# A change to a kernel

A Trainium2 kernel in raw Bass. Each change is traced through the code before it is run; then its result is given, and at the end why.

## The inputs

From the reference program:

~~~python
kernel_name = 'mk_gnn_resnorm_d2_gnn_r8_a703b8'
_drawn_inputs = setup_inputs
~~~

## The kernel

This version passes the check below. Parts that the changes do not touch are left out, as marked.

~~~python
import concourse.bass as bass
from concourse import mybir
from contextlib import ExitStack
import numpy as np
fp32 = mybir.dt.float32
bf16 = mybir.dt.bfloat16
i32 = mybir.dt.int32
ALU = mybir.AluOpType
ACT = mybir.ActivationFunctionType
AX = mybir.AxisListType
P = 128
N_NODES = 6250
N_EDGES = 200000
GROUPS = 8
Q = GROUPS // 4
TILES = 1568
STEPS = TILES // GROUPS
SLOTS = P * TILES
NODE_TILES = 50
NODE_ROWS = NODE_TILES * P
PAD_NODE = NODE_ROWS - 1
ROUND = 32
HI, LO = 32, 64
# ... lines 24 to 29 left out
MASK_TILES = EP // MASK_PARTS
# ... lines 31 to 40 left out
SPANC = TILES // SPANS
# ... lines 42 to 52 left out
class Grouping:
    def __init__(self, name, shift, by_tile):
        self.name, self.shift, self.by_tile = name, shift, by_tile
        self.width = 1 << shift
        self.buckets = -(-N_NODES // self.width)
        self.step = SPAN // self.width
        self.tiles = -(-N_EDGES // P)
        self.tile_cols = -(-(self.tiles + ROUND) // P)
        most = self.tiles + self.buckets // self.step if by_tile else self.buckets + N_EDGES // P
        self.visits = -(-most // ROUND) * ROUND
        self.cols = -(-self.visits // P)
class Rank:
    pass
class Stage:
    pass
# ... lines 68 to 74 stand in the diff
    def sem(n):
        return nc.alloc_semaphore(name=f"{stage}{g.name}_{n}")
    R.digits = beside.digits if beside else sb("digits", [P, 2, TILES], bf16)
# ... lines 78 to 84 stand in the diff
    R.s_row = sb("s_row", [P, g.buckets])
    R.ds_row = sb("ds_row", [P, row])
    R.mask = sb("mask", [P, row])
    R.junk = sb("junk", [P, row])
    R.ones = sb("ones", [P, row])
    R.vtab = sb("vtab", [P, 4, g.cols])
    R.vtab_i = sb("vtab_i", [P, g.cols], i32)
    if not counts_only:
        R.digit_i = beside.digit_i if beside else sb("digit_i", [P, TILES], i32)
# ... lines 94 to 103 stand in the diff
        R.last_row = sb("last_row", [P, row + 1])
        R.steps_i = sb("steps_i", [P, row], i32)
    R.s_onehot_ready = sem("onehot_ready")
    R.s_onehot_counted = sem("onehot_counted")
    R.s_counted = sem("counted")
    R.s_sums_ready = sem("sums_ready")
    R.s_sums_done = sem("sums_done")
    R.s_hi_t_ps = sem("hi_t_ps")
    R.s_hi_t_ready = sem("hi_t_ready")
    R.s_eq_ps = sem("eq_ps")
    R.s_earlier_ready = sem("earlier_ready")
    R.s_hist_ps = sem("hist_ps")
    R.s_count_ready = sem("count_ready")
    R.s_rank_ps = sem("rank_ps")
    R.s_rank_read = sem("rank_read")
    R.s_dve = sem("dve")
    R.s_digits = sem("digits")
    R.s_tables_ready = sem("tables_ready")
    R.s_tables_out = sem("tables_out")
    R.s_rows_in = sem("rows_in")
    R.s_visits_ready = sem("visits_ready")
    R.s_visits_out = sem("visits_out")
    return R
def rank_digits(nc, dve, g, R, node, digit_i, s_digits):
# ... lines 128 to 131 left out
    nc.vector.tensor_scalar(digit_i, node[:, :], g.shift, LO - 1, ALU.logical_shift_right, ALU.bitwise_and).then_inc(s_digits, 1)
# ... lines 133 to 143 left out
def rank_counts(nc, R, par, start, stop):
    for q in range(Q):
        hi, lo = (tile[:, par, 4 * q:4 * q + 4, :].rearrange("p g k -> p (g k)") for tile in (R.onehot_hi, R.onehot_lo))
        last = nc.tensor.matmul(R.ps_h[:, q, :, :], hi, lo, start=start and q == 0, stop=stop and q == Q - 1)
    return last
def rank_vector(nc, dve, g, R, C, node, s_node, rounds, counting=True, placing=True):
# ... lines 150 to 166 left out
    small = R.small
# ... lines 168 to 182 left out
    nc.vector.tensor_copy(small[:, 8, 1:2], small[:, 7, LO - 1:LO]).then_inc(R.s_sums_ready, 1)
# ... lines 184 to 198 left out
    def places():
# ... lines 200 to 203 left out
        def place(step, par):
            base = step * per_step + first
            dve.wait_ge(R.s_hist_ps, step + 1)
            nc.vector.tensor_tensor(R.fresh[:, :, :, :], R.ps_h[:, :, :, :], own, ALU.mult).then_inc(R.s_dve, 1)
            dve.wait_ge(R.s_rank_ps, step + 1)
            nc.vector.tensor_tensor(R.picked[:, :, :], R.ps_g[:, :, :], R.onehot_lo[:, par, :, :], ALU.mult).then_inc(R.s_dve, 1)
            dve.wait_ge(R.s_dve, base + 1)
            nc.vector.tensor_tensor(R.count[:, :, :, :], R.count[:, :, :, :], R.fresh[:, :, :, :], ALU.add).then_inc(R.s_count_ready, 1)
            dve.wait_ge(R.s_dve, base + 2)
            nc.vector.tensor_reduce(R.pos_f[:, bass.ds(step * GROUPS, GROUPS)], R.picked[:, :, :], AX.X, ALU.add).then_inc(R.s_rank_read, 1)
# ... lines 214 to 281 left out
def rank_tensor(nc, pe, g, R, C, counting=True, placing=True):
# ... lines 283 to 298 left out
    nc.tensor.matmul(R.ps_s[:, LO:2 * LO], C["groups_before"], R.small[:, 0, :], start=True, stop=True).then_inc(R.s_sums_done, 1)
    pe.wait_ge(R.s_sums_ready, 2)
    nc.tensor.matmul(R.ps_s[:, 2 * LO:2 * LO + 2], C["digits_before"], R.small[:, 8, 0:2], start=True, stop=True).then_inc(R.s_sums_done, 1)
    def step(s, par, first):
# ... lines 303 to 308 left out
        if not first:
            pe.wait_ge(R.s_earlier_ready, s * Q)
# ... lines 311 to 323 left out
        for slot in range(GROUPS):
            b, q = slot // Q, slot % Q
            if slot % 4 == 0:
                pe.wait_ge(R.s_earlier_ready, s * Q + slot // 4 + 1)
# ... lines 328 to 338 left out
def rank_scalar(nc, act, g, R, C, D, placing=True):
    def step(s, first):
# ... lines 341 to 345 left out
        for b in range(Q):
            act.wait_ge(R.s_eq_ps, s * Q + b + 1)
            nc.scalar.activation(R.earlier[:, 4 * b:4 * b + 4, :].rearrange("p (b q) n -> p b q n", q=Q), R.ps_eq[:, 2 * b:2 * b + 2, 0:Q, :], ACT.Relu).then_inc(R.s_earlier_ready, 1)
# ... lines 349 to 356 left out
    def tables():
        act.wait_ge(R.s_tables_ready, 1)
        if g.by_tile:
            tiles = P * g.tile_cols
            act.dma_start(D["s"].rearrange("(h l) -> h l", l=LO), R.small[0:HI, 9, :]).then_inc(R.s_tables_out, 16)
# ... lines 362 to 367 left out
        else:
            act.dma_start(D["vb"].rearrange("(h l) -> h l", l=LO), R.small[0:HI, 10, :]).then_inc(R.s_tables_out, 16)
            act.dma_start(D["s"].rearrange("(h l) -> h l", l=LO), R.small[0:HI, 11, :]).then_inc(R.s_tables_out, 16)
# ... lines 371 to 374 left out
        act.dma_start(D["bucket"].rearrange("(p c) -> p c", c=g.cols), R.vtab[:, 2, :]).then_inc(R.s_visits_out, 16)
        act.dma_start(D["start"].rearrange("(p c) -> p c", c=g.cols), R.vtab_i[:, :]).then_inc(R.s_visits_out, 16)
# ... lines 377 to 380 left out
def rank_constants(groupings):
    k = np.arange(P)
    gp, hi = k // 32, k % 32
    out = {
        "iota": np.tile(np.arange(P, dtype=np.float32), (P, 1)),
        "ident": np.eye(P, dtype=np.float32),
        "not_earlier": np.tile(-(k[:, None] >= k[None, :]).astype(np.float32), (1, Q)),
        "own_group": np.repeat(gp[:, None] == np.arange(4)[None, :], LO, axis=1).astype(np.float32),
        "all_groups": (hi[:, None] == hi[None, :]).astype(np.float32),
        "groups_before": ((hi[:, None] == hi[None, :]) & (gp[:, None] < gp[None, :])).astype(np.float32),
        "digits_before": ((gp[:, None] == gp[None, :]) & (hi[:, None] < hi[None, :])).astype(np.float32),
# ... lines 392 to 400 left out
    for g in groupings:
        out["visit_" + g.name] = np.arange(P * g.cols, dtype=np.float32).reshape(P, g.cols)
        if g.by_tile:
            out["tile_end"] = (np.arange(P * g.tile_cols, dtype=np.float32) * P + (P - 1)).reshape(P, g.tile_cols)
    return out
# ... lines 406 to 414 stand in the diff
        self.s_begun = s_begun
        self.s_staged = nc.alloc_semaphore(name=f"{name}_staged")
def load_attributes(engine, S, parts, t, r, size=CHUNK):
    for dram, at in parts:
        engine.dma_start(S.stage[:, r, 0:size, at:at + dram.shape[2]], dram[:, bass.ds((t * 2 + r) * size, size), :]).then_inc(S.s_in[r], 16)
def load_all_attributes(sp, S, parts):
    for r in range(2):
        load_attributes(sp, S, parts, 0, r)
    with sp.Fori(1, CHUNKS // 2) as t:
        for r in range(2):
            sp.wait_ge(S.s_out[r], t * (16 * CHUNK))
            load_attributes(sp, S, parts, t, r)
def scatter_records(nc, pool, S, n_parts, src, dst, R, out):
    def chunk(t, r, first):
        c = t * 2 + r
        if not first:
            pool.wait_ge(S.s_out[r], t * (16 * CHUNK))
        pool.wait_ge(R.s_rank_read, c * 2 + 2)
        pool.sem_inc(S.s_begun, 1)
        at = bass.ds(c * CHUNK, CHUNK)
        nc.gpsimd.tensor_copy(S.stage[:, r, 0:CHUNK, S.width - 2].bitcast(i32), src[:, at]).then_inc(S.s_staged, 1)
        nc.gpsimd.tensor_copy(S.stage[:, r, 0:CHUNK, S.width - 1].bitcast(i32), dst[:, at]).then_inc(S.s_staged, 1)
        nc.gpsimd.tensor_copy(S.place[:, r, :], R.pos_f[:, at]).then_inc(S.s_staged, 1)
        pool.wait_ge(S.s_in[r], (t + 1) * (16 * n_parts))
        pool.wait_ge(S.s_staged, c * 3 + 3)
        pool.sem_inc(S.s_begun, 1)
# ... lines 441 to 448 left out
    for r in range(2):
        pool.wait_ge(S.s_out[r], 16 * CHUNK * (CHUNKS // 2))
def load_rank_constants(nc, ctx, sem, A, ident, ident16, iota, first, stage=""):
    G0, G1 = A["groupings"]
    def sb(n, s, d=fp32):
        return ctx.enter_context(nc.sbuf_tensor(stage + n, s, d))
# ... lines 455 to 470 left out
    def make(dve):
# ... lines 472 to 476 left out
        nc.vector.tensor_copy(iota16[:, :], iota[:, 0:LO]).then_inc(s_made, 1)
    made = {"iota": iota16, "ident16": ident16[:, :], **{n: t[:, :] for n, t in sums.items()}, **{"visit_" + n: t for n, t in visit_no.items()}}
    return (made, load, make) if first else ({**made, "own_group": own_group[:, :, :], "not_earlier": not_earlier[:, :], "tile_end": tile_end}, load, make)
def gnn_kernel(nc, A, out, scratch):
    D0 = 160
    NS, NV = 64, 32
    VG = 4
    G0, G1 = A["groupings"]
    REC0, REC1 = 34, 22
# ... lines 486 to 493 left out
    with outer:
        def sb_in(ctx, stage=""):
            return lambda n, s, d=fp32: ctx.enter_context(nc.sbuf_tensor(stage + n, s, d))
        def ps_in(ctx, stage=""):
            return lambda n, s, d=fp32: ctx.enter_context(nc.psum_tensor(stage + n, s, d))
        def sem_in(ctx, stage=""):
            return lambda n: ctx.enter_context(nc.semaphore(stage + n))
        sb = sb_in(outer)
# ... lines 502 to 504 left out
        s_begun = sem_in(outer)("begun")
# ... lines 506 to 524 left out
        with nc.cleanup_on_exit(), ExitStack() as ctx:
            sb, ps = sb_in(ctx), ps_in(ctx)
            def sem(n):
                return nc.alloc_semaphore(name=n)
            C, load_constants, make_constants = load_rank_constants(nc, ctx, sem, A, ident, ident16, iota, True)
            rel_row = sb("rel_row", [P, 2, EP * P], mybir.dt.uint8)
            pos_f = sb("pos_f", [P, TILES])
# ... lines 532 to 546 left out
            stage = sb("stage", [P, 2, EP, MSG])
# ... lines 548 to 566 left out
            with ExitStack() as pro:
                sb, ps = sb_in(pro), ps_in(pro)
                FULL, REST = TILES // P, TILES % P
# ... lines 570 to 582 left out
                one = sb("one", [P, 1])
                all_ones = sb("all_ones", [P, P])
                before = sb("before", [P, P])
# ... lines 586 to 589 left out
                small = sb("small", [P, 8, SRC_BUCKETS])
# ... lines 591 to 604 left out
                s_small, s_sums_ps, s_ends = (sem(n) for n in ("small", "sums_ps", "ends"))
                s_off, s_eq, s_run, s_took = (sem(n) for n in ("off", "eq", "run", "took"))
                s_end_ps, s_end, s_past, s_group_ps, s_group = (sem(n) for n in ("end_ps", "end", "past", "group_ps", "group"))
                with nc.Block() as block:
                    @block.sync
                    def _(sp):
                        flat_dst, flat_src = (A[n].rearrange("p t -> (p t)") for n in ("dst", "src"))
                        for tile, flat, s in ((src_t, flat_src, s_src_t), (dst_t, flat_dst, s_dst_t)):
# ... lines 613 to 616 left out
                            sp.dma_start(tile[0:REST, FULL, :], flat[FULL * P * P:].rearrange("(p e) -> p e", e=P)).then_inc(s, 16)
                        sp.dma_start(before[:, :], A["before"]).then_inc(s_made, 16)
                        sp.dma_start(pos_f[:, TILES - PAD_TILES:], A["pad_place"]).then_inc(s_made, 16)
# ... lines 620 to 647 left out
                    def _(dve):
# ... lines 649 to 651 left out
                        nc.vector.memset(one[:, :], 1.0).then_inc(s_made, 16)
                        nc.vector.memset(all_ones[:, :], 1.0).then_inc(s_made, 16)
                        nc.vector.memset(pos_f[:, 0:TILES - PAD_TILES], 0.0).then_inc(s_made, 16)
                        nc.vector.memset(neg_at[:, TILES:], 0.0).then_inc(s_made, 16)
# ... lines 656 to 675 left out
                        nc.vector.tensor_scalar(base_f[:, :], first_f[:, :, 0], float(NODE_ROWS - P), None, ALU.min).then_inc(s_base, 1)
# ... lines 677 to 702 left out
                        def count(u):
# ... lines 704 to 708 left out
                        def take(u):
# ... lines 710 to 712 left out
                            nc.vector.copy_predicated(pos_f[:, 0:SPANC], bits[:, u, :], ps_x[:, u % 4, 0:SPANC]).then_inc(s_took, 1)
# ... lines 714 to 739 left out
                    def _(act):
                        act.wait_ge(s_bucket_ps, 1)
                        nc.scalar.copy(bucket[:, :], ps_x[:, :, :].rearrange("p a b -> p (a b)")[:, 0:TILES]).then_inc(s_bucket, 1)
# ... lines 743 to 756 left out
                        nc.scalar.copy(loc[:, :], ps_x[:, :, :].rearrange("p a b -> p (a b)")[:, 0:TILES]).then_inc(s_local, 1)
# ... lines 758 to 761 left out
                        act.dma_start(rel_rows[FULL * P:, :], rel_u8[0:REST, FULL, :]).then_inc(s_rows_out, 16)
# ... lines 763 to 772 left out
                    def _(pe):
# ... lines 774 to 777 left out
                        for b in range(BLOCKS):
                            cols, rows = rows_of(bucket_t, b)
# ... lines 780 to 791 left out
                        for b in range(BLOCKS):
                            cols, rows = rows_of(local_t, b)
# ... lines 794 to 808 left out
            with ExitStack() as main:
                sb, ps = sb_in(main), ps_in(main)
                xt = sb("xt", [P, P])
# ... lines 812 to 859 left out
                with nc.Block(no_gpsimd_drain=True) as block:
# ... lines 861 to 916 left out
                    def _(dve):
# ... lines 918 to 924 left out
                        def places(t, at, key, fresh, s, lo, hi):
                            def count(i):
# ... lines 927 to 937 left out
                            def take(i):
# ... lines 939 to 941 left out
                                dve.sem_inc(s_begun, 1)
                                nc.vector.copy_predicated(found[:, :], bits[:, i, :], ps_run[:, i % 2, :]).then_inc(s_took, 1)
                                nc.vector.tensor_copy(next_place[:, bass.ds(key + i, 1)], ps_run[:, i % 2, SPANC - 1:SPANC]).then_inc(s_next, 1)
                            cols = slice(SPANC, 2 * SPANC) if at is None else bass.ds(at, SPANC)
                            if fresh and lo == 0:
# ... lines 947 to 951 left out
                                else:
                                    dve.wait_ge(s_fresh, s + 1)
                                    dve.sem_inc(s_begun, 1)
# ... lines 955 to 959 left out
                            if hi == UNITS:
                                dve.wait_ge(s_took, t * UNITS + UNITS)
                                dve.sem_inc(s_begun, 1)
                                nc.vector.tensor_copy(pos_f[:, cols], found[:, :]).then_inc(s_kept, 1)
                        def masks(t, r, first=False):
# ... lines 965 to 974 left out
                            for part in range(MASK_PARTS):
                                cols = slice(part * MASK_TILES * P, (part + 1) * MASK_TILES * P)
# ... lines 977 to 1077 left out
                    def _(act):
                        def turn_xt():
                            nc.scalar.copy(xt[:, :].rearrange("p (q n) -> p q n", q=4), ps_xt.rearrange("p (n q) -> p q n", q=4)).then_inc(s_ev, 1)
# ... lines 1081 to 1100 left out
                        def find(t, r, at, key):
                            units = unit_parts(r)
                            cols = slice(SPANC, 2 * SPANC) if at is None else bass.ds(at, SPANC)
                            if at is not None or r:
                                act.wait_ge(s_eq, t * 2 + r)
                                act.sem_inc(s_begun, 1)
                            for i in units:
                                nc.scalar.activation(off[:, i - units.start, :], bucket[:, cols], ACT.Abs, bias=iota[:, bass.ds(key + i, 1)], scale=-1.0).then_inc(s_off, 1)
# ... lines 1109 to 1111 left out
                            act.sem_inc(s_begun, 1)
# ... lines 1113 to 1120 left out
                        def epoch(t, r, counted, first=False, last=False, span=None):
# ... lines 1122 to 1127 left out
                            nc.scalar.copy(place[:, r, :], pos_f[:, bass.ds(n * EP, EP)]).then_inc(s_place, 1)
# ... lines 1129 to 1171 left out
                    def _(pe):
# ... lines 1173 to 1183 left out
                        def step_a(n):
# ... lines 1185 to 1187 left out
                            product(ps_y[2], 0, XY, W12, xt, w_xy).then_inc(s_y, 1)
# ... lines 1189 to 1250 left out
                                last.then_inc(s_quad_ps, 1)
                        pe.wait_ge(s_flat_q, 5)
# ... lines 1253 to 1261 stand in the diff
        wu1_b = node_sb("wu1_b", [NV, D0])
        wu0_a = node_sb("wu0_a", [P, D0])
        wc_a = node_sb("wc_a", [P, D0])
        w_rest = node_sb("w_rest", [REST, D0])
        wn_a = node_sb("wn_a", [P, 2, P])
        wn_b = node_sb("wn_b", [P, 2, NV])
        factor1 = node_sb("factor1", [P, 2])
        s_wzero, s_w1, s_scaled, s_wc_ps, s_wc = (node_sem(n) for n in ("wzero", "w1", "scaled", "wc_ps", "wc"))
        def ranks(ctx, sem):
            sb, ps = sb_in(ctx, "any_"), ps_in(ctx, "any_")
# ... lines 1272 to 1285 stand in the diff
                sp.dma_start(src[:, :], A["src"]).then_inc(s_src, 16)
                sp.dma_start(dst[:, :], A["dst"]).then_inc(s_dst, 16)
                load_all_attributes(sp, S0, parts0)
                load_all_attributes(sp, S1, parts1)
            stage.sync = sync
            def vector(dve):
                rank_vector(nc, dve, G0, R0, C, src, s_src, rounds_i[0:1, 0:1])
                rank_vector(nc, dve, G1, R1, C, dst, s_dst, rounds_i[0:1, 1:2])
            stage.vector = vector
            def tensor(pe):
                rank_tensor(nc, pe, G0, R0, C)
                rank_tensor(nc, pe, G1, R1, C)
            stage.tensor = tensor
            def scalar(act):
                rank_scalar(nc, act, G0, R0, C, scratch["tables0"])
                rank_scalar(nc, act, G1, R1, C, scratch["tables1"])
            stage.scalar = scalar
            def gpsimd(pool):
                pool.wait_ge(s_src, 16)
                pool.wait_ge(s_dst, 16)
                scatter_records(nc, pool, S0, 1, src, dst, R0, rec0)
                scatter_records(nc, pool, S1, 2, src, dst, R1, rec1)
            stage.gpsimd = gpsimd
            return stage
        def buckets(ctx, sem):
# ... lines 1311 to 1316 stand in the diff
            w_ez = sb("w_ez", [P, 4, NV])
            w_nz = sb("w_nz", [P, 4, P])
            factor = sb("factor", [P, 4])
            vis_start = sb("vis_start", [1, P * G0.cols], i32)
# ... lines 1321 to 1323 left out
            picked = sb("picked", [P, BATCHES0, BATCH0])
            in_bucket = sb("in_bucket", [P, 1])
            rel2 = sb("rel2", [P, BATCHES0])
            rec = sb("rec", [P, RING, VG, REC0])
            xg = sb("xg", [P, RING, VG, D0])
            rel = sb("rel", [P, 2, VG])
# ... lines 1330 to 1336 stand in the diff
            begun = sb("begun", [1, 8])
            ps_a = ps("ps_a", [P, 2, VG, 8 * 32])
# ... lines 1339 to 1347 left out
            s_za, s_zb = sem("za"), sem("zb")
# ... lines 1349 to 1354 left out
            FREE = {"z": RING, "za": 2, "zb": 2, "o_ps": 2, "o": 1, "win": 1, "acc": 2}
            def load_records(engine, visits, t, i):
                n = t * RING + i
                engine.wait_ge(s_z, n + 1)
                engine.sem_inc(s_begun, 1)
# ... lines 1360 to 1363 left out
            def sync(sp):
# ... lines 1365 to 1392 left out
                sp.sem_inc(s_begun, 1)
            stage.sync = sync
            def gpsimd(pool):
# ... lines 1396 to 1398 left out
                def group(t, i):
# ... lines 1400 to 1402 left out
                    pool.sem_inc(s_begun, 1)
                    for v in range(VG):
                        nc.gpsimd.indirect_dma_start(out=xg[:, i, v, :], out_offset=None, in_=A["x"],
                                                     in_offset=bass.IndirectOffsetOnAxis(ap=rec[:, i, v, REC0 - 1:REC0].bitcast(i32), axis=0)).then_inc(s_xg[i // 2], 16)
# ... lines 1407 to 1410 left out
                pool.sem_inc(s_begun, 1)
            stage.gpsimd = gpsimd
            def vector(dve):
# ... lines 1414 to 1431 left out
                def products(t, h, g):
# ... lines 1433 to 1437 left out
                    nc.vector.tensor_tensor(rel[:, g % 2, :], rec[:, i, :, REC0 - 2].bitcast(i32), first_node[:, bass.ds(n * VG, VG)], ALU.subtract).then_inc(s_dve, 1)
# ... lines 1439 to 1446 left out
                def add_window(k):
# ... lines 1448 to 1452 left out
                    nc.vector.tensor_tensor(acc_b[:, at], acc_b[:, at], ps_w[0:NV + 1, 1, :], ALU.add).then_inc(s_acc, 1)
# ... lines 1454 to 1472 left out
                nc.vector.memset(acc_b[:, :], 0.0).then_inc(s_acc, 1)
# ... lines 1474 to 1476 left out
                with dve.Fori(1, ROUNDS0) as t:
                    with dve.If(t < rounds):
                        for h in range(2):
                            batch(t, h)
                    with dve.If(t == rounds - 1):
# ... lines 1482 to 1487 stand in the diff
                rounds = rounds_of(act, 0)
                def evacuate(t, h, g):
# ... lines 1490 to 1494 left out
                    rows = slice(g * VG * 8, (g + 1) * VG * 8)
                    nc.scalar.copy(za[:, h, :, rows].rearrange("p b (v m) -> p b v m", v=VG), ps_a[:, g % 2, :, 0:8 * 24].rearrange("p v (m b) -> p b v m", b=24)).then_inc(s_za, 1)
                    nc.scalar.copy(zb[:, h, :, :, rows], ps_b[:, g % 2, 0:2 * P].rearrange("p (s r b) -> p s b r", s=2, b=4)).then_inc(s_zb, 1)
# ... lines 1498 to 1521 left out
                act.sem_inc(s_begun, 1)
            stage.scalar = scalar
            def tensor(pe):
# ... lines 1525 to 1544 left out
                def contract(k, h):
                    pe.wait_ge(s_za, k * GPB0 + (GPB0 + FREE["za"]))
                    pe.wait_ge(s_zb, k * GPB0 + (GPB0 + FREE["zb"]))
# ... lines 1548 to 1583 left out
                pe.sem_inc(s_begun, 1)
            stage.tensor = tensor
            return stage
        with nc.cleanup_on_exit(), nc.Block() as block:
            with ExitStack() as ctx:
                sb, ps = sb_in(ctx), ps_in(ctx)
                def sem(n):
                    return nc.alloc_semaphore(name=n)
# ... lines 1592 to 1602 left out
                ps_tb = [ps(f"ps_tb{b}", [P, 512]) for b in range(2)]
                s_in = [sem(f"z_in{i}") for i in range(RINGZ)]
                s_clear, s_local, s_sum, s_add = (sem(n) for n in ("z_clear", "z_local", "z_sum", "z_add"))
                s_tp, s_ta, s_tb = (sem(n) for n in ("z_tp", "z_ta", "z_tb"))
                def set_size(s):
                    return min(SET, NODE_TILES - s * SET) * P
                def set_cols(s):
                    return slice(s * SET * P, s * SET * P + set_size(s))
                def rounds_of_groups(engine):
                    return engine.value_load(group_rounds[0:1, 0:1], min_val=1, max_val=GROUP_ROUNDS)
                def load(engine, t, u):
                    n = t * GROUP_UNROLL + u
                    row = engine.value_load(group_row[0:1, bass.ds(n, 1)], min_val=0, max_val=(GROUPS_MAX - 1) * GROUP_ROWS)
                    engine.wait_ge(s_sum, n + 1)
                    engine.dma_start(rows_in[:, u % RINGZ, :, :], msgs[bass.ds(row, GROUP_ROWS), :].rearrange("(p j) w -> p j w", p=P)).then_inc(s_in[u % RINGZ], 16)
                @block.sync
                def _(sp):
# ... lines 1620 to 1624 left out
                    sp.wait_ge(s_wzero, 3)
# ... lines 1626 to 1628 left out
                              (w_rest[NV:NV + 1, :], A["bu"].rearrange("(o d) -> o d", o=1)), (factor1[:, :], A["factor1"]), (vec[:, :], A["node_vec1"])]
                    for c, (scal, vect) in enumerate((("Wl1_0", "Wl1_1"), ("Wsc0", "Wsc1"))):
                        pieces += [(wn_a[0:64, c, 0:64], A[scal]), (wn_a[64:96, c, 64:96], A[vect]),
# ... lines 1632 to 1637 stand in the diff
                    with act.Fori(0, GROUP_ROUNDS) as t:
# ... lines 1639 to 1644 stand in the diff
                            nc.scalar.copy(wc_a[:, :], ps_g[0][:, 0:D0]).then_inc(s_wc, 1)
                            nc.scalar.copy(w_rest[64:REST, :], ps_g[1][0:NV + 1, 0:D0]).then_inc(s_wc, 1)
                        act.wait_ge(s_tp, s + 1)
                        nc.scalar.copy(acc_a[:, set_cols(s)], ps_ta[s % 2][:, 0:set_size(s)]).then_inc(s_ta, 1)
                    nc.scalar.activation(wn_a[:, :, :], wn_a[:, :, :], ACT.Copy, scale=factor1[:, 0:1]).then_inc(s_scaled, 1)
                    nc.scalar.activation(wn_b[:, :, :], wn_b[:, :, :], ACT.Copy, scale=factor1[:, 1:2]).then_inc(s_scaled, 1)
                @block.gpsimd
                def _(pool):
                    nc.gpsimd.memset(acc[:, :, :], 0.0).then_inc(s_clear, 1)
# ... lines 1654 to 1659 stand in the diff
                    def locate(t, u):
                        dve.wait_ge(s_in[u % RINGZ], t * (16 * GROUP_UNROLL // RINGZ) + (u // RINGZ + 1) * 16)
                        nc.vector.tensor_tensor(local[:, u % RINGZ, :, :], iota[:, :].unsqueeze(1).broadcast_to([P, PER, P]),
                                                rows_in[:, u % RINGZ, :, D0 + 1].unsqueeze(2).broadcast_to([P, PER, P]), ALU.is_equal).then_inc(s_local, 1)
                    def add(n, bank):
                        k = dve.value_load(group_bucket[0:1, bass.ds(n, 1)], min_val=0, max_val=SRC_BUCKETS + 1)
                        dve.wait_ge(s_sum, n + (RINGZ + 1))
# ... lines 1667 to 1671 left out
                    for u in range(GROUP_UNROLL):
                        locate(0, u)
                        if u == AHEADZ:
                            dve.wait_ge(s_clear, 1)
# ... lines 1676 to 1684 left out
                    dve.sem_inc(s_clear, 1)
                    for s in range(SETS):
                        if s == MIDDLE:
                            dve.wait_ge(s_w1, WEIGHTS1)
# ... lines 1689 to 1695 stand in the diff
                    def total(t, u):
                        n = t * GROUP_UNROLL + u
# ... lines 1698 to 1701 left out
                        last.then_inc(s_sum, 1)
                    pe.sem_inc(s_sum, RINGZ)
# ... lines 1704 to 1707 left out
                    pe.wait_ge(s_clear, 2)
                    def turn(s):
                        if s >= 2:
                            pe.wait_ge(s_ta, s - 1)
                            pe.wait_ge(s_tb, s - 1)
                        for w in range(set_size(s) // P):
                            at = slice(w * P, w * P + P)
                            nc.tensor.transpose(ps_ta[s % 2][:, at], acc[:, s * SET + w, 0:P], ident[:, :])
                            last = nc.tensor.transpose(ps_tb[s % 2][0:NV + 1, at], acc[:, s * SET + w, P:W1_], ident[:, :])
                        last.then_inc(s_tp, 1)
                    for s in range(SETS):
                        if s == MIDDLE:
                            pe.wait_ge(s_w1, WEIGHTS1)
                            nc.tensor.matmul(ps_g[0][:, 0:D0], wm_ta[:, 0:P], wu1_a[:, :], start=True, stop=False)
                            nc.tensor.matmul(ps_g[0][:, 0:D0], wm_tb[:, 0:P], wu1_b[:, :], start=False, stop=True)
# ... lines 1723 to 1729 stand in the diff
                summed = buckets(ctx, lambda n: nc.alloc_semaphore(name="z_" + n))
            @block.sync
            def _(sp):
                with sp.If(edges_out_of_order(sp) > 0):
                    meet(sp, s_meet, 1)
                    ranked.load(sp)
                    meet(sp, s_meet, 2)
# ... lines 1737 to 1742 stand in the diff
                    meet(pool, s_meet, 1)
                    meet(pool, s_meet, 2)
                    ranked.gpsimd(pool)
                    meet(pool, s_meet, 3)
                    summed.gpsimd(pool)
            @block.vector
            def _(dve):
                with dve.If(edges_out_of_order(dve) > 0):
                    meet(dve, s_meet, 1)
                    ranked.make(dve)
                    meet(dve, s_meet, 2)
                    ranked.vector(dve)
                    meet(dve, s_meet, 3)
                    summed.vector(dve)
            @block.scalar
            def _(act):
                with act.If(edges_out_of_order(act) > 0):
                    meet(act, s_meet, 1)
                    meet(act, s_meet, 2)
                    ranked.scalar(act)
                    meet(act, s_meet, 3)
                    summed.scalar(act)
            @block.tensor
            def _(pe):
                with pe.If(edges_out_of_order(pe) > 0):
                    meet(pe, s_meet, 1)
                    meet(pe, s_meet, 2)
                    ranked.tensor(pe)
                    meet(pe, s_meet, 3)
                    summed.tensor(pe)
        with ExitStack() as ctx:
# ... lines 1774 to 1782 stand in the diff
            rstd = sb("rstd", [P, 2, 1])
            x1 = sb("x1", [P, XB, D0])
            x1t = sb("x1t", [P, TB, 2, P])
            out_fs = sb("out_fs", [P, FB, 2, D0])
# ... lines 1787 to 1806 stand in the diff
                        sp.wait_ge(s_base1, i + 1)
                        sp.dma_start(base_tab[cols(i), :], out_fs[:, i % FB, 1, :]).then_inc(s_st[i % FB], 16)
                    for b in range(FB):
# ... lines 1810 to 1836 stand in the diff
                    def moments(i):
                        dve.wait_ge(s_u, i + 1)
                        if i >= 2:
# ... lines 1840 to 1845 left out
                    def normalise(i):
# ... lines 1847 to 1851 left out
                        if i >= XB:
                            dve.wait_ge(s_base1, i - XB + 1)
# ... lines 1854 to 1861 left out
                def _(act):
# ... lines 1863 to 1878 left out
                    for i in range(NODE_TILES + 3):
                        if i < NODE_TILES:
                            deviation(i)
                        if 0 <= i - 2 < NODE_TILES:
# ... lines 1883 to 1886 left out
                def _(pe):
                    pe.wait_ge(s_wc, 2)
                    pe.wait_ge(s_scaled, 4)
                    def update(i):
                        if i >= 3:
                            pe.wait_ge(s_x1, i - 2)
# ... lines 1893 to 1900 stand in the diff
                    def transposes(i):
                        if i >= TB:
# ... lines 1903 to 1913 left out
                    for i in range(NODE_TILES + 3):
                        if i < NODE_TILES:
                            update(i)
                        if 0 <= i - 2 < NODE_TILES:
# ... lines 1918 to 1922 left out
        def edge_records(ctx, sem):
# ... lines 1924 to 1931 left out
            same = sb("same", [P, G1.visits])
# ... lines 1933 to 1962 left out
            def load_records(engine, visits, t, h, first):
                k = t * AHEAD + h
                if not first:
# ... lines 1966 to 1968 left out
                    engine.sem_inc(s_begun, 1)
# ... lines 1970 to 1973 left out
            def sync(sp):
# ... lines 1975 to 1981 left out
                sp.dma_start(first_node[:, :], tab["bucket"][0:G1.visits].rearrange("(o v) -> o v", o=1).broadcast_to([P, G1.visits])).then_inc(s_tab, 16)
# ... lines 1983 to 1990 left out
            def gpsimd(pool):
                rounds = rounds_of(pool, 1)
                nc.gpsimd.memset(wfc1[:, :, :], 0.0).then_inc(s_zero, 1)
                def group(t, i, first):
# ... lines 1995 to 1998 left out
                    pool.sem_inc(s_begun, 1)
                    for v in range(VG):
                        nc.gpsimd.indirect_dma_start(out=fg[:, i, v, :], out_offset=None, in_=f_tab,
                                                     in_offset=bass.IndirectOffsetOnAxis(ap=rec[:, i // GPB1, i % GPB1 * VG + v, REC1 - 2:REC1 - 1].bitcast(i32), axis=0)).then_inc(s_fg[i // GPB1], 16)
# ... lines 2003 to 2009 left out
            def vector(dve):
# ... lines 2011 to 2015 left out
                nc.vector.tensor_tensor(same[:, 1:], first_node[:, 1:], first_node[:, :G1.visits - 1], ALU.is_equal).then_inc(s_prep, 1)
                dve.wait_ge(s_prep, 4)
                nc.vector.tensor_scalar(first_node[:, :], first_node[:, :], float(G1.width), None, ALU.mult).then_inc(s_prep, 1)
                dve.wait_ge(s_prep, 5)
                def onehots(t, h, first=False):
# ... lines 2021 to 2025 left out
                    nc.vector.tensor_tensor(rel[:, h % 2, :], rows[:, :, REC1 - 1].bitcast(i32), first_node[:, bass.ds(k * BATCH1, BATCH1)], ALU.subtract).then_inc(s_dve, 1)
# ... lines 2027 to 2033 left out
                def message(t, h, g, step, first):
# ... lines 2035 to 2041 left out
                    part, c = step % 2, (0, 64, 128, 160)[step]
# ... lines 2043 to 2091 left out
            def scalar(act):
# ... lines 2093 to 2130 left out
                with act.Fori(1, ROUNDS1 - 1) as t:
# ... lines 2132 to 2134 left out
                    with act.If(t == rounds - 2):
# ... lines 2136 to 2142 left out
                        act.sem_inc(s_begun, 1)
# ... lines 2144 to 2223 left out
        def node_records(ctx, sem):
# ... lines 2225 to 2238 left out
            count = sb("count", [P, 2, 4])
# ... lines 2240 to 2246 left out
            ps_tb = [ps(f"ps_tb{r}", [P, 512]) for r in range(2)]
# ... lines 2248 to 2416 left out
        s_meet = sem_in(outer)("q_meet")
        with ExitStack() as sems, nc.Block() as block:
            with ExitStack() as ctx:
# ... lines 2420 to 2423 left out
                BATCHES = TILES // BATCH
# ... lines 2425 to 2471 left out
                LATE = 3
# ... lines 2473 to 2479 left out
                s_full, s_clear, s_fc, s_fr = (sem(n) for n in ("full", "clear", "fc", "fr"))
# ... lines 2481 to 2696 left out
                def _(act):
# ... lines 2698 to 2755 left out
                    ENDS = 2 * BATCHES + LATE
# ... lines 2757 to 2902 left out
def kernel(**inputs):
# ... lines 2904 to 2907 left out
    G0, G1 = Grouping("src", 2, True), Grouping("dst", 5, False)
    a = {k: np.asarray(v) for k, v in inputs.items()}
    cols = _vectors_by_component(32)
# ... lines 2911 to 2952 left out
    A, given = {"groupings": (G0, G1)}, {}
    for n, v in arrays.items():
        v = np.ascontiguousarray(v)
        given["in_" + n] = v
        A[n] = nc.dram_tensor("in_" + n, v.shape, my.dt.from_np(v.dtype), kind="ExternalInput").ap()
# ... lines 2958 to 2962 left out
    S = {"rec0": scratch("rec0", (SLOTS, 34)), "rec1": scratch("rec1", (SLOTS, 22)), "f": scratch("f", (NODE_ROWS, 160)),
         "base": scratch("base", (NODE_ROWS, 160)), "sums": scratch("sums", (G1.visits, P, 161)), "tables0": tables(G0), "tables1": tables(G1)}
# ... lines 2965 to 2971 left out
~~~

## The check

Each version is built for the chip and then run in the instruction-level simulator with its race detector on. The run must end, and the outputs must be finite and agree with the reference within bounds. A version can fail by a data race, a semaphore race, a deadlock, NaN or inf, wrong values, a read of memory that it has not written, or a refusal by the build. The simulator fills memory that was never written with NaN and refuses most reads of bytes that still belong to an earlier tile. The race detector takes semaphore waits and drains, with what follows from them, as order. Queue order serves between TensorE's matmuls and transposes, except in the row-tile case below; on another engine it does not order a compute instruction's write after an earlier compute instruction's read, whatever the distance. It also counts as data races, when nothing orders them, two engines on one PSUM bank and 32-partition quadrant, reads included; two matmuls from different row tiles of one tiling mode into one bank and quadrant; and two Pool instructions in which different Q7 cores both read or both write the same 16 partitions, the cores being counted from each operand's start partition. A wait on an engine's compute instruction covers its earlier compute instructions. Most reads of SBUF or PSUM bytes last written under another tensor's name are refused, padding included.

## Change 1, to the kernel above

~~~diff
--- before.py
+++ after.py
@@ -68,7 +68,7 @@
 def meet(engine, s_meet, times):
     engine.drain().then_inc(s_meet, 1)
     engine.wait_ge(s_meet, 5 * times)
-def alloc_rank(ctx, nc, g, banks, counts_only, stage="", beside=None):
+def alloc_rank(ctx, nc, g, banks, counts_only, stage="", beside=None, room=None):
     R = Rank()
     def sb(n, s, d=fp32):
         return ctx.enter_context(nc.sbuf_tensor(f"{stage}{g.name}_{n}", s, d))
@@ -78,7 +78,7 @@
     R.onehot_hi = sb("onehot_hi", [P, 2, GROUPS, HI], bf16)
     R.onehot_lo = sb("onehot_lo", [P, 2, GROUPS, LO], bf16)
     R.by_group = sb("by_group", [P, Q, LO])
-    R.small = sb("small", [P, 16, LO])
+    R.small = sb("small", [P, 16, LO]) if room is None else room(16 * LO).rearrange("p (a l) -> p a l", l=LO)
     R.small_i = sb("small_i", [P, 2, LO], i32)
     row = P * g.tile_cols if g.by_tile else g.buckets
     R.vb_row = sb("vb_row", [P, row + 1])
@@ -94,10 +94,10 @@
         R.hi_t = sb("hi_t", [P, Q, P], bf16)
         R.hi_t32 = sb("hi_t32", [P, Q, P])
         R.earlier = sb("earlier", [P, GROUPS, P], bf16)
-        R.count = sb("count", [P, Q, 4, LO])
-        R.fresh = sb("fresh", [P, Q, 4, LO])
-        R.picked = sb("picked", [P, GROUPS, LO])
-        R.pos_f = sb("pos_f", [P, TILES])
+        R.count = sb("count", [P, Q, 4, LO]) if room is None else room(Q * 4 * LO).rearrange("p (q g l) -> p q g l", q=Q, g=4)
+        R.fresh = sb("fresh", [P, Q, 4, LO]) if room is None else room(Q * 4 * LO).rearrange("p (q g l) -> p q g l", q=Q, g=4)
+        R.picked = sb("picked", [P, GROUPS, LO]) if room is None else room(GROUPS * LO).rearrange("p (g l) -> p g l", l=LO)
+        R.pos_f = sb("pos_f", [P, TILES]) if room is None else room(TILES)
         R.ps_t, R.ps_eq, R.ps_g, R.ps_h, R.ps_s = banks
     if g.by_tile:
         R.tile_last = sb("tile_last", [P, g.tile_cols])
@@ -406,9 +406,9 @@
 CHUNK = 2 * GROUPS
 CHUNKS = TILES // CHUNK
 class Scatter:
-    def __init__(self, ctx, nc, s_begun, name, width):
+    def __init__(self, ctx, nc, s_begun, name, width, at):
         self.name, self.width = name, width
-        self.stage = ctx.enter_context(nc.sbuf_tensor(f"{name}_stage", [P, 2, CHUNK, width], fp32))
+        self.stage = at.rearrange("p (r k w) -> p r k w", r=2, k=CHUNK)
         self.place = ctx.enter_context(nc.sbuf_tensor(f"{name}_place", [P, 2, CHUNK], i32))
         self.s_in = [nc.alloc_semaphore(name=f"{name}_in{r}") for r in range(2)]
         self.s_out = [nc.alloc_semaphore(name=f"{name}_out{r}") for r in range(2)]
@@ -1253,9 +1253,13 @@
                         nc.tensor.matmul(ps_at[:, 0:QUADS], one_row[0:1, :], row_q[0:1, :], start=True, stop=True).then_inc(s_row_ps, 1)
         acc_ctx = ExitStack()
         acc_a = sb_in(acc_ctx)("acc_a", [P, NODE_ROWS])
-        acc_b = sb_in(acc_ctx)("acc_b", [NV + 1, NODE_ROWS])
         node_sb, node_sem = sb_in(acc_ctx, "n_"), sem_in(acc_ctx, "n_")
         REST = 64 + NV + 1
+        xt_a = node_sb("xt_a", [P, NODE_ROWS])
+        rest = node_sb("rest", [REST, NODE_ROWS])
+        ENDS = (2, 6, 14, 30, NODE_TILES)
+        PARTS = [slice(lo * P, hi * P) for lo, hi in zip((0,) + ENDS, ENDS)]
+        s_xt = [node_sem(f"xt{c}") for c in range(len(ENDS))]
         wm_ta = node_sb("wm_ta", [P, D0 + 1])
         wm_tb = node_sb("wm_tb", [NV, D0 + 1])
         wu1_a = node_sb("wu1_a", [P, D0])
@@ -1272,14 +1276,18 @@
             C, load, make = load_rank_constants(nc, ctx, sem, A, ident, ident16, iota, False, "any_")
             src, dst = (acc_a[:, n * TILES:(n + 1) * TILES].bitcast(i32) for n in range(2))
             s_src, s_dst = sem("s_src"), sem("s_dst")
-            S1 = Scatter(ctx, nc, s_begun, "edges1", REC1)
+            used = [0]
+            def room(columns):
+                used[0] += columns
+                return xt_a[:, used[0] - columns:used[0]]
+            S1 = Scatter(ctx, nc, s_begun, "edges1", REC1, room(2 * CHUNK * REC1))
             parts0 = [(A["edge_attr_32"], 0)]
             parts1 = [(A["edge_attr_16"], 0), (A["edge_attr_4"], 16)]
-            S0 = Scatter(ctx, nc, s_begun, "edges0", REC0)
+            S0 = Scatter(ctx, nc, s_begun, "edges0", REC0, room(2 * CHUNK * REC0))
             banks = (ps("rank_t", [P, Q, P], bf16), ps("rank_eq", [P, 4, 4, P]), ps("rank_g", [P, GROUPS, LO]),
                      ps("rank_h", [P, Q, 4, LO]), ps("rank_s", [P, 3 * LO]))
             R0 = alloc_rank(ctx, nc, G0, banks, False, "any_")
-            R1 = alloc_rank(ctx, nc, G1, banks, False, "any_", R0)
+            R1 = alloc_rank(ctx, nc, G1, banks, False, "any_", R0, room)
             stage = Stage()
             stage.load, stage.make = load, make
             def sync(sp):
@@ -1311,6 +1319,7 @@
             sb, ps = sb_in(ctx, "z_"), ps_in(ctx, "z_")
             RING = 2 * GPB0
             CX, CS, CY, CZ = 0, NV, NV + NS, P
+            acc_b = rest[0:NV + 1, :]
             w_es = sb("w_es", [P, 8, P])
             w_ex = sb("w_ex", [P, 8, NV + NS])
             w_ey = sb("w_ey", [P, 8, NS + NV])
@@ -1330,7 +1339,7 @@
             onehot = sb("onehot", [P, 2, BATCH0, 8])
             outer_p = sb("outer_p", [P, 2, VG, 8, 32])
             za = sb("za", [P, 2, 24, P])
-            zb = sb("zb", [P, 2, 2, 4, P])
+            zb = xt_a[:, 0:2 * 2 * 4 * P].rearrange("p (a b c n) -> p a b c n", a=2, b=2, c=4)
             o_sb = sb("o_sb", [P, 2 * P])
             onehot2 = sb("onehot2", [P, WIN])
             ones = sb("ones", [P, 1])
@@ -1482,6 +1491,10 @@
                         add_window(t * 2)
                         second_onehot(t * 2 + 1)
                         add_window(t * 2 + 1)
+                dve.drain()
+                nc.vector.tensor_copy(rest[64:REST, :], acc_b[:, :]).then_inc(s_summed, 1)
+                dve.wait_ge(s_summed, 1)
+                nc.vector.memset(rest[NV:64, :], 1.0).then_inc(s_summed, 1)
                 dve.sem_inc(s_begun, 1)
             stage.vector = vector
             def scalar(act):
@@ -1632,6 +1645,8 @@
                                    (wn_a[96:128, c, 96:128], A[vect]), (wn_b[96:128, c, :], A[vect])]
                     for tile, dram in pieces:
                         sp.dma_start(tile, dram).then_inc(s_w1, 16)
+                    for c, part in enumerate(PARTS):
+                        sp.dma_start(xt_a[:, part], A["xT"][0:P, part]).then_inc(s_xt[c], 16)
                 @block.scalar
                 def _(act):
                     rounds = rounds_of_groups(act)
@@ -1639,6 +1654,8 @@
                         with act.If(t < rounds):
                             for u in range(1, GROUP_UNROLL, 2):
                                 load(act, t, u)
+                    for c, part in enumerate(PARTS):
+                        act.dma_start(rest[0:NV, part], A["xT"][P:D0, part]).then_inc(s_xt[c], 16)
                     for s in range(SETS):
                         if s == MIDDLE:
                             act.wait_ge(s_wc_ps, 1)
@@ -1654,6 +1671,9 @@
                     nc.gpsimd.memset(w_rest[:, :], 0.0).then_inc(s_wzero, 1)
                     nc.gpsimd.memset(wn_a[:, :, :], 0.0).then_inc(s_wzero, 1)
                     nc.gpsimd.memset(wn_b[:, :, :], 0.0).then_inc(s_wzero, 1)
+                    pool.wait_ge(s_clear, 1)
+                    pool.wait_ge(s_wzero, 3)
+                    nc.gpsimd.memset(rest[NV:64, :], 1.0)
                 @block.vector
                 def _(dve):
                     rounds = rounds_of_groups(dve)
@@ -1689,7 +1709,7 @@
                             nc.vector.scalar_tensor_tensor(wu0_a[:, 0:P], ident[:, :], 2.0, wu0_a[:, 0:P], ALU.mult, ALU.add).then_inc(s_scaled, 1)
                             nc.vector.scalar_tensor_tensor(w_rest[0:NV, P:D0], ident[0:NV, 0:NV], 2.0, w_rest[0:NV, P:D0], ALU.mult, ALU.add).then_inc(s_scaled, 1)
                         dve.wait_ge(s_tp, s + 1)
-                        nc.vector.tensor_copy(acc_b[:, set_cols(s)], ps_tb[s % 2][0:NV + 1, 0:set_size(s)]).then_inc(s_tb, 1)
+                        nc.vector.tensor_copy(rest[64:REST, set_cols(s)], ps_tb[s % 2][0:NV + 1, 0:set_size(s)]).then_inc(s_tb, 1)
                 @block.tensor
                 def _(pe):
                     rounds = rounds_of_groups(pe)
@@ -1723,7 +1743,7 @@
                             nc.tensor.matmul(ps_g[1][0:NV + 1, 0:D0], wm_ta[:, P:D0 + 1], wu1_a[:, :], start=True, stop=False)
                             nc.tensor.matmul(ps_g[1][0:NV + 1, 0:D0], wm_tb[:, P:D0 + 1], wu1_b[:, :], start=False, stop=True).then_inc(s_wc_ps, 1)
                         turn(s)
-            s_meet = nc.alloc_semaphore(name="z_meet")
+            s_meet, s_summed, s_again = (nc.alloc_semaphore(name=n) for n in ("z_meet", "z_summed", "z_again"))
             with ExitStack() as ctx:
                 ranked = ranks(ctx, lambda n: nc.alloc_semaphore(name="any_" + n))
             with ExitStack() as ctx:
@@ -1737,6 +1757,10 @@
                     ranked.sync(sp)
                     meet(sp, s_meet, 3)
                     summed.sync(sp)
+                    sp.wait_ge(s_summed, 2)
+                    sp.dma_start(xt_a[:, :], A["xT"][0:P, :]).then_inc(s_again, 16)
+                    sp.dma_start(rest[0:NV, :], A["xT"][P:D0, :]).then_inc(s_again, 16)
+                    sp.wait_ge(s_again, 32)
             @block.gpsimd
             def _(pool):
                 with pool.If(edges_out_of_order(pool) > 0):
@@ -1774,9 +1798,6 @@
             sb, ps, sem = sb_in(ctx, "n_"), ps_in(ctx, "n_"), sem_in(ctx, "n_")
             XB, FB, TB = 6, 4, 2
             BEHIND = 12
-            ENDS = (2, 6, 14, 30, NODE_TILES)
-            xt_a = sb("xt_a", [P, NODE_ROWS])
-            rest = sb("rest", [REST, NODE_ROWS])
             stats = sb("stats", [P, 2, 6])
             mean_var = sb("mean_var", [P, 3, 2])
             std = sb("std", [P, 2, 1])
@@ -1787,20 +1808,15 @@
             ps_u = [ps(f"ps_u{r}", [P, 512]) for r in range(3)]
             ps_t = [ps(f"ps_t{r}", [P, 512]) for r in range(TB)]
             ps_fs = [ps(f"ps_fs{r}", [P, 512]) for r in range(TB)]
-            s_xt = [sem(f"xt{c}") for c in range(len(ENDS))]
-            s_one, s_sum, s_u = (sem(n) for n in ("one", "sum", "u"))
+            s_u = sem("u")
             s_bn, s_var, s_std, s_rstd, s_x1 = (sem(n) for n in ("bn", "var", "std", "rstd", "x1"))
             s_t, s_x1t, s_fs_ps, s_fs, s_base1 = (sem(n) for n in ("t", "x1t", "fs_ps", "fs", "base1"))
             s_st = [sem(f"st{b}") for b in range(FB)]
-            PARTS = [slice(lo * P, hi * P) for lo, hi in zip((0,) + ENDS, ENDS)]
             def cols(i):
                 return slice(i * P, i * P + P)
             with nc.Block() as block:
                 @block.sync
                 def _(sp):
-                    for c, part in enumerate(PARTS):
-                        sp.dma_start(xt_a[:, part], A["xT"][0:P, part]).then_inc(s_xt[c], 16)
-                        sp.dma_start(rest[0:NV, part], A["xT"][P:D0, part]).then_inc(s_xt[c], 16)
                     for i in range(NODE_TILES):
                         sp.wait_ge(s_fs, i + 1)
                         sp.dma_start(f_tab[cols(i), :], out_fs[:, i % FB, 0, :]).then_inc(s_st[i % FB], 16)
@@ -1810,27 +1826,11 @@
                         sp.wait_ge(s_st[b], 32 * len(range(b, NODE_TILES, FB)))
                 @block.gpsimd
                 def _(pool):
-                    def pick(i):
-                        nc.gpsimd.tensor_copy(rest[64:REST, cols(i)], acc_b[:, cols(i)]).then_inc(s_sum, 1)
                     def add_base(i):
                         pool.wait_ge(s_fs, i + 1)
                         pool.wait_ge(s_x1, i + 1)
                         nc.gpsimd.tensor_tensor(out_fs[:, i % FB, 1, :], out_fs[:, i % FB, 1, :], x1[:, i % XB, :], ALU.add).then_inc(s_base1, 1)
-                    for c, part in enumerate(PARTS):
-                        nc.gpsimd.memset(rest[NV:64, part], 1.0).then_inc(s_one, 1)
-                        if c < 2:
-                            pool.wait_ge(s_one, c + 1)
-                            for i in range(part.start // P, part.stop // P):
-                                pick(i)
-                            pool.wait_ge(s_sum, ENDS[c])
-                    pool.wait_ge(s_one, len(PARTS))
-                    for i in range(ENDS[1], NODE_TILES):
-                        pick(i)
-                        pool.wait_ge(s_sum, i + 1)
-                        if i >= BEHIND:
-                            add_base(i - BEHIND)
-                            pool.wait_ge(s_base1, i - BEHIND + 1)
-                    for i in range(NODE_TILES - BEHIND, NODE_TILES):
+                    for i in range(NODE_TILES):
                         add_base(i)
                 @block.vector
                 def _(dve):
@@ -1893,8 +1893,6 @@
                         c = sum(i >= end for end in ENDS)
                         if i == 0 or i in ENDS:
                             pe.wait_ge(s_xt[c], 32)
-                            pe.wait_ge(s_one, c + 1)
-                        pe.wait_ge(s_sum, i + 1)
                         nc.tensor.matmul(ps_u[i % 3][:, 0:D0], acc_a[:, cols(i)], wc_a[:, :], start=True, stop=False)
                         nc.tensor.matmul(ps_u[i % 3][:, 0:D0], xt_a[:, cols(i)], wu0_a[:, :], start=False, stop=False)
                         nc.tensor.matmul(ps_u[i % 3][:, 0:D0], rest[:, cols(i)], w_rest[:, :], start=False, stop=True).then_inc(s_u, 1)
~~~

### Trace

1. The diff, hunk by hunk.
 - `alloc_rank` gains `room`; with it `small`, `count`, `fresh`, `picked` and `pos_f` become views.
 - `Scatter.stage` becomes a view of `at`.
 - `acc_b` leaves `acc_ctx`; `xt_a`, `rest`, `ENDS`, `PARTS` and five `s_xt` enter it.
 - `ranks` defines `room` over `xt_a` for S1, S0 and R1.
 - `buckets` takes `acc_b = rest[0:NV + 1, :]` and `zb` from `xt_a`, and its DVE tail copies to `rest[64:REST]` and fills `rest[NV:64]`.
 - In the z part, SP loads `xt_a`, ACT loads `rest[0:NV]`, Pool fills `rest[NV:64]`, and DVE evacuates `ps_tb` into `rest[64:REST]`.
 - `s_summed` and `s_again` are new; SP reloads xT at the end of the conditional part.
 - The node phase loses its own `xt_a`, `rest`, `s_one`, `s_sum`, the picks and their waits.

2. Does `room` stay inside `xt_a`? S1 takes 2*16*22 = 704 columns, S0 takes 2*16*34 = 1088 (1792 so far). R1 takes small 1024 (2816), count 512 (3328), fresh 512 (3840), picked 512 (4352), pos_f 1568 (5920). `xt_a` has 6400 columns. The views are disjoint and in bounds. `zb` needs 2048 columns. The dim products match: 2*4*64 = 512 and 8*64 = 512.

3. Space. The ranks stage gains 25600 B of persistent tile and sheds 5920*4 = 23680 B, a net 1920 B. The buckets stage gains 25600 - 8192 = 17408 B. The z part gains 25600 B, because `acc_b` (25600 B over all partitions) goes while two tiles of that size arrive. The node phase shrinks by 25600 B. The other z and bucket tiles are partly left out, so no total can be formed. This stays a residual risk.

4. Are the new operands legal? `rest[64:REST]` is partitions 64 to 96, 33 rows, as the output of a VectorE copy from PSUM partitions 0 to 32. Each operand takes its partitions from dim 0, and the output is fp32. `rest[NV:64]` is partitions 32 to 63. Neither has two SBUF inputs. In `add_window` the operands stay at partition 0, since `rest[0:33]` starts there. Legal.

5. Who writes what PE reads in `rest[:, cols(i)]`, K = 97? Rows 0 to 31 come from ACT's DMAs, 32 to 63 from the Pool memset, 64 to 96 from the DVE copies. All 97 are written under the name of `rest`. Over s, `set_cols(s)` covers 0 to 6400 columns. `xt_a` is covered by `PARTS`: 0-256, 256-768, 768-1792, 1792-3840, 3840-6400. No hole.

6. Is the DMA data awaited? Each `s_xt[c]` receives 16 from SP and 16 from ACT, and PE executes `pe.wait_ge(s_xt[c], 32)` at i = 0, 2, 6, 14, 30. These indices equal 0 and the ENDS members below 50, with c = 0 to 4. Only the full total of both transfers meets 32, so a partial count cannot pass. `s_xt` comes from `node_sem`, entered before `cleanup_on_exit()`, and lives through the node block.

7. Is the Pool memset, which has no increment, ordered before PE's reads? It lies in the z/conditional Block, while PE's reads lie in a later `nc.Block()`. DVE's last rows, read by PE in the node block, lean on the same boundary. The option `no_gpsimd_drain=True` is set on a different Block only, so here Pool is drained at the end. The boundary closes the removed `s_one` and `s_sum` waits.

8. Can `pool.wait_ge(s_clear, 1)` be met by a different increment? Pool's memset of `acc` adds 1; DVE adds 1 with `dve.sem_inc(s_clear, 1)`, but only after its own `dve.wait_ge(s_clear, 1)`. So the first count is always Pool's. `s_wzero` reaches 3 by Pool's memsets only. After both waits the new memset, whose cores are counted from partition 32, follows completed Pool instructions. No overlap with `w_rest` or the others exists anyway.

9. Do the three writers of `rest` collide in the z part? Partitions 0-31, 32-63 and 64-96 are disjoint. `xt_a` has the SP DMA alone. `turn(s)` reads `acc`, not `rest`. PE's reuse of `ps_tb[s % 2]` waits for `s_tb`, which the renamed copy still increments. Closed.

10. The Pool loop in the node phase is now `for i in range(NODE_TILES): add_base(i)`. At i = 0 it waits for s_fs 1 and s_x1 1; at i = 25 for 26 and 26; at i = 49 for 50 and 50. Each instruction covers slot i % 4 of `out_fs` and slot i % 6 of `x1`, over all 128 partitions, so the same core owns the same rows. Slot reuse at i + 4 passes through `s_base1`, SP's store and `s_st`; ACT's wait on the last is in left-out lines but untouched. DVE's `dve.wait_ge(s_base1, i - XB + 1)` guards `x1`. The dropped waits on `s_base1` guarded nothing else: the old tail ran twelve calls without them, and the pick instructions that ran between are gone. Without a lag, could a cycle arise? `s_fs` and `s_x1` come from ACT and DVE, whose needs on Pool are older tiles (i - 6, i - 4). No cycle.

11. The conditional part, if entered. SP issues `xt_a` DMAs in the z part without waiting, then `meet`, `ranked.load`, `meet`, `ranked.sync`. The latter's `load_attributes` writes S0.stage and S1.stage inside `xt_a`. Does anything order the earlier xT DMAs before them? `meet` is an engine drain plus a count; the Trainium skill says DMAs through one engine are not ordered and that only the completion semaphore tells that data has landed. `s_xt` is awaited only by PE in the node block. The same holds for ACT's DMAs into `rest[0:NV]` against `nc.vector.memset(acc_b[:, :], 0.0)`. If nothing else orders them, that is a write-write race wherever `edges_out_of_order(...) > 0`.

12. Is that branch entered on the checked inputs? Step 11 matters only then. The value is run-time data, and the printed input lines give just `_drawn_inputs = setup_inputs`. The unconditional first phase computes places, `rel_row` relative to a tile's first node, message rows and groups, and the z part sums them; the branch redoes this sum generally for edges out of order. An ordinary path built around ordered edges suggests inputs that have them. This is not proven by a printed line.

13. The rest of the branch. DVE drains, copies `acc_b` to `rest[64:97]`, counts 1, waits, fills 32-63 (row 32 was the copy's last source row, so the wait is needed and present), and counts 2. SP waits for 2, reloads `xt_a` and `rest[0:32]`, and waits for 32. `zb` readers on PE precede DVE's last `add_window`, which consumes their product. The R1 views are separated from `zb` by `meet(…, 3)`. `s_summed` has DVE increments only. All of this is sound apart from the doubt of step 11.

14. Names. `ENDS` and `REST` are bound before use; the later `ENDS = 2 * BATCHES + LATE` is local to a nested `act` function. `BEHIND` is merely unused.

15. Forecast. On the ordinary path the riskiest new access is PE's read of `xt_a` and `rest` loaded a block earlier, closed by `pe.wait_ge(s_xt[c], 32)` and by the Block boundary for the Pool and DVE rows. A possible defect is the unwaited xT load against the reuse of `xt_a` and `rest` in the conditional part, if nothing else orders them, met only with out-of-order edges. After it comes the unformed space total of the z part. The likelier outcome is a pass; a data race is the first alternative.

Verdict before the run: it passes the check (chance of passing: 70 in 100).

### Result

The version passed the check. It also gave the right result on a Trainium2 chip.

## Why change 1 passed

A near version failed with a data race:

~~~text
RaceCondition: Serialization hazard (Pool instruction with Q7 core 2 writing SBUF partitions 32-47 then Pool instruction with Q7 core 0 writing SBUF partitions 32-47): the earlier instruction is Pool instruction #1579 and engine Pool is only synchronized with Pool instructions through #1578 when the current instruction issues; two Q7 cores both reading, or both writing, the same 16 SBUF partitions at the same time can corrupt data and hang the Pool engine (seen on trn2 hardware). Make the Pool engine wait for the earlier instruction's completion before it issues the current one.
Earlier instruction:
[cut]
~~~

From that version to this one:

~~~diff
--- before.py
+++ after.py
@@ -1669,8 +1669,10 @@
                 def _(pool):
                     nc.gpsimd.memset(acc[:, :, :], 0.0).then_inc(s_clear, 1)
-                    nc.gpsimd.memset(rest[NV:64, :], 1.0)
                     nc.gpsimd.memset(w_rest[:, :], 0.0).then_inc(s_wzero, 1)
                     nc.gpsimd.memset(wn_a[:, :, :], 0.0).then_inc(s_wzero, 1)
                     nc.gpsimd.memset(wn_b[:, :, :], 0.0).then_inc(s_wzero, 1)
+                    pool.wait_ge(s_clear, 1)
+                    pool.wait_ge(s_wzero, 3)
+                    nc.gpsimd.memset(rest[NV:64, :], 1.0)
                 @block.vector
                 def _(dve):
~~~

The place most easily broken is the new Pool write `nc.gpsimd.memset(rest[NV:64, :], 1.0)`. Its operand starts at partition 32, so Q7 core 0 writes partitions 32-47. In `nc.gpsimd.memset(acc[:, :, :], 0.0)` and the other start-0 memsets, core 2 writes those partitions. The rule, from the check's text and the message: two Pool instructions in which different Q7 cores write the same 16 partitions need a completion wait or an explicit drain between them. Different bytes do not help, and neither does Pool queue order.

The near version put the `rest` memset directly behind the `acc` memset. Its message reports core 2, then core 0, writing 32-47, with Pool synchronized only through #1578 and the earlier instruction #1579. That pair is likely the `acc` memset followed by the `rest` memset.

Here the memset comes last, behind `pool.wait_ge(s_clear, 1)` and `pool.wait_ge(s_wzero, 3)`. The first count of `s_clear` can only be Pool's, because DVE's `dve.sem_inc(s_clear, 1)` follows its own `dve.wait_ge(s_clear, 1)`. The three `s_wzero` counts cover `w_rest`, `wn_a` and `wn_b`. PE reads the loaded columns only after `pe.wait_ge(s_xt[c], 32)`, that is 16 from SP and 16 from ACT.

The trace in hindsight. The forecast was right. Step 8 decided it with the two Pool waits. Its words "No overlap with `w_rest` or the others exists anyway" are false for this hazard: the bytes differ, but `acc`, `w_rest`, `wn_a` and `wn_b` start at partition 0 and `rest[NV:64]` at 32, so cores 2 and 0 share partitions 32-47. The recounted numbers hold: 5920 of 6400 columns, 1920, 17408 and 25600 B, and thresholds at 0, 2, 6, 14 and 30. The build settles the space doubt of step 3. Steps 7 (Pool drained at the Block's end), 12 (branch not entered) and 13 (order of the `zb` readers) rest on left-out lines or a guess. By the printed lines, step 11's question about the xT loads stays open; no run shown is known to enter that branch.

To carry over. When a Pool instruction on a partition-offset operand is added beside Pool instructions that start at partition 0, count the Q7 cores from each operand's start. Where different cores write the same 16 partitions, look for a wait on the earlier instruction's completion or an explicit drain, even if the tensors differ.
